# A change to a kernel

A Trainium2 kernel in raw Bass. Each change is traced through the code before it is run; then its result is given, and at the end why.

## The inputs

From the reference program:

~~~python
kernel_name = 'mk_flamingo_gated_d4_seqx_r8_118cc3'
~~~

The reference program's inputs, by name, type and shape:

~~~text
x: float32 [32, 64, 128]
ctx_768: float32 [32, 64, 96]
g_xattn: float32 [4]
g_ffn: float32 [4]
L0_xattn_W_d2v: float32 [128, 96]
L0_xattn_b_d2v: float32 [128]
L0_xattn_W_img: float32 [128, 128]
L0_xattn_b_img: float32 [128]
L0_xattn_W_txt: float32 [128, 128]
L0_xattn_b_txt: float32 [128]
L0_xattn_W_att0: float32 [64, 128]
L0_xattn_b_att0: float32 [64]
L0_xattn_W_att1: float32 [64, 128]
L0_xattn_b_att1: float32 [64]
L0_xattn_W_f1: float32 [512, 256]
L0_xattn_b_f1: float32 [512]
L0_xattn_W_f2: float32 [128, 512]
L0_xattn_b_f2: float32 [128]
L0_ffn_w_gate: float32 [384, 128]
L0_ffn_w_up: float32 [384, 128]
L0_ffn_w_down: float32 [128, 384]
L1_xattn_W_Q: float32 [128, 128]
L1_xattn_W_K: float32 [96, 128]
L1_xattn_W_V: float32 [96, 128]
L1_xattn_W_O: float32 [128, 128]
L1_xattn_ln_lat_g: float32 [128]
L1_xattn_ln_lat_b: float32 [128]
L1_xattn_ln_in_g: float32 [96]
L1_xattn_ln_in_b: float32 [96]
L1_ffn_switch_w: float32 [128, 8]
L1_ffn_switch_b: float32 [8]
L1_ffn_w1: float32 [8, 128, 512]
L1_ffn_b1: float32 [8, 512]
L1_ffn_w2: float32 [8, 512, 128]
L1_ffn_b2: float32 [8, 128]
L2_xattn_Wq: float32 [128, 128]
L2_xattn_bq: float32 [128]
L2_xattn_Wk: float32 [96, 128]
L2_xattn_bk: float32 [128]
L2_xattn_Wv: float32 [96, 128]
L2_xattn_bv: float32 [128]
L2_xattn_Wo: float32 [128, 128]
L2_xattn_bo: float32 [128]
L2_ffn_ln1_g: float32 [128]
L2_ffn_ln1_b: float32 [128]
L2_ffn_attn_w: float32 [128, 128]
L2_ffn_ln2_g: float32 [128]
L2_ffn_ln2_b: float32 [128]
L2_ffn_gate_w: float32 [8, 128]
L2_ffn_gate_proj: float32 [8, 512, 128]
L2_ffn_up_proj: float32 [8, 512, 128]
L2_ffn_down_proj: float32 [8, 128, 512]
L3_xattn_Wq: float32 [128, 1024]
L3_xattn_Wk: float32 [96, 1024]
L3_xattn_Wv: float32 [96, 1024]
L3_xattn_Wo: float32 [1024, 128]
L3_xattn_bo: float32 [128]
L3_ffn_gate_w: float32 [128, 8]
L3_ffn_gate_b: float32 [8]
L3_ffn_w1: float32 [8, 128, 512]
L3_ffn_b1: float32 [8, 512]
L3_ffn_w2: float32 [8, 512, 128]
L3_ffn_b2: float32 [8, 128]
~~~

## The kernel

This version passes the check below. Parts that the changes do not touch are left out, as marked.

~~~python
from contextlib import ExitStack
import numpy as np
import concourse.bass as bass
from concourse import mybir
F32 = mybir.dt.float32
BF16 = mybir.dt.bfloat16
I32 = mybir.dt.int32
U32 = mybir.dt.uint32
ALU = mybir.AluOpType
ACT = mybir.ActivationFunctionType
AX = mybir.AxisListType
RED = bass.bass_isa.ReduceOp
P = 128
B, S, D, C = 32, 64, 128, 96
T = B * S
NT = T // P
NG = B // 4
GT = 4 * S
CH = 512
NC = T // CH
E = 8
F = 512
NF = F // P
I0 = 384
NI = I0 // P
BLK = 32
EPS = 1e-5
TABLE = 14080
ARENA = TABLE + 3 * E * F
MAGIC = 1.5 * 2.0 ** 23
TOPK = {1: 1, 2: 2, 3: 2}
NQ = {l: -(-(TOPK[l] * NT + E - 1) // 4) * 4 for l in TOPK}
QB = {l: sum(NQ[m] for m in TOPK if m < l) for l in TOPK}
HMM = {1: 1, 2: 2, 3: 1}
HB = {l: sum(NQ[m] * HMM[m] for m in TOPK if m < l) for l in TOPK}
KB = {l: sum(TOPK[m] for m in TOPK if m < l) for l in TOPK}
GB = {l: NG * (l - 1) for l in TOPK}
UB = {l: 4 * GB[l] for l in TOPK}
WE = {1: 2 * F + D + NF, 2: 3 * F, 3: 2 * F + D + NF}
UNITS = 4
LAYERS = 4
class Own:
    def __init__(self, eng, sem, default):
        self.eng, self.sem, self.default = eng, sem, default
        self.base, self.n, self.pending = {}, {}, []
    def __call__(self, ins, name=None, by=1):
        name = name or self.default
        ins.then_inc(self.sem(name), by)
        self.add(name, by)
        return ins
    def add(self, name, by):
        self.n[name] = self.n.get(name, 0) + by
        if name not in self.pending:
            self.pending.append(name)
    def wait(self):
        for name in self.pending:
            self.eng.wait_ge(self.sem(name), self.base.get(name, 0) + self.n[name])
        self.pending = []
    def enter(self, i, steps):
        self.outer, self.steps = dict(self.n), steps
        for name, k in steps.items():
            self.base[name] = self.n.get(name, 0) + i * k
            self.n[name] = 0
    def leave(self, turns):
        for name, k in self.steps.items():
            assert self.n[name] == k, (name, self.n[name], k)
            self.n[name] = self.outer.get(name, 0) + turns * k
        self.base, self.pending = {}, list(self.steps)
def flamingo_kernel(nc, a, out, last=2 * LAYERS):
    ctx = ExitStack()
    with ctx:
        def sb(name, shape, dt=F32):
            return ctx.enter_context(nc.sbuf_tensor(name, shape, dt))
        sems = {}
        def sem(name):
            if name not in sems:
                sems[name] = ctx.enter_context(nc.semaphore(name))
            return sems[name]
        ps = ctx.enter_context(nc.psum_tensor("ps", [P, 8, CH], F32))
# ... lines 80 to 85 left out
        before = sb("before", [P, P], BF16)
        onesb = sb("onesb", [P, P], BF16)
        zero = sb("zero", [P, D])
        magic = sb("magic", [P, 1])
# ... lines 90 to 104 left out
        def view(lo, n, p=P):
            return arena[0:p, lo:lo + n]
# ... lines 107 to 109 left out
        w0 = sb("w0", [P, 2144])
        q0 = sb("q0", [P, 2144], BF16)
        q0T = sb("q0T", [P, 17, P], BF16)
        wsum = sb("wsum", [P, 7])
# ... lines 114 to 130 left out
        WIN = {1: P, 2: P, 3: 1024}
        HEADS = {1: 8, 2: 16, 3: 16}
# ... lines 133 to 164 left out
        sorted_x = nc.dram_tensor("sorted_x", (max(NQ.values()) * P, D), F32, kind="Internal").ap()
        sorted_y = nc.dram_tensor("sorted_y", (max(NQ.values()) * P, D), F32, kind="Internal").ap()
        loads = {}
        N_PAR = {}
        block = ctx.enter_context(nc.Block())
        def table(l):
            return view(TABLE, E * WE[l]).rearrange("p (e n) -> p e n", e=E)
# ... lines 172 to 180 left out
        def _(sp):
            def load(dst, src, s):
                loads[s.name] = loads.get(s.name, 0) + 1
                sp.dma_start(dst, src, allow_slow_non_contiguous=True).then_inc(s, 16)
# ... lines 185 to 198 left out
            def col(v):
                return v.rearrange("(p o) -> p o", o=1)
# ... lines 201 to 244 left out
            for l in (1, 2, 3):
# ... lines 246 to 268 left out
                def load_tile(i, s_):
                    rows_ = sorted_x[bass.ds((4 * i + s_) * P, P), :] if not isinstance(i, int) else \
                        sorted_x[(4 * i + s_) * P:(4 * i + s_ + 1) * P, :]
                    sp.dma_start(xq[:, s_, :], rows_).then_inc(sem(f"xq_loaded{s_}"), 16)
                def store_tiles(i):
                    sp.wait_ge(sem("y_taken"), QB[l] + 4 * i + 6)
                    if isinstance(i, int):
                        dst, src = sorted_y[4 * i * P:4 * (i + 1) * P, :], yall[:, 4 * i:4 * i + 4, :]
                    else:
                        dst, src = sorted_y[bass.ds(i * 4 * P, 4 * P), :], yall[:, bass.ds(4 * i, 4), :]
                    sp.dma_start(dst.rearrange("(q p) d -> p q d", p=P), src).then_inc(sem("y_stored"), 16)
# ... lines 280 to 320 left out
        NSUB = {1: 2, 2: 4}
        ctxs = view(0, GT, C)
        def att(l):
            w = WIN[l]
            o = 256
            d = {}
            d["q"] = view(o, w // P * GT).rearrange("p (c t) -> p c t", t=GT)
            o += 2048
            n = 8 if l == 3 else 128 // HEADS[l] and (32 // (P // HEADS[l]))
            d["k"] = view(o, n * GT).rearrange("p (c t) -> p c t", t=GT)
            o += 2048
            if l == 3:
# ... lines 333 to 349 left out
        SCALE = {0: 128.0 ** -0.5, 1: 0.25, 2: 8.0 ** -0.5, 3: 0.125}
        CLAMP = 10000.0 / SCALE[2]
        SQRTS = {"one": 1, "two": 2, "both": 2}
# ... lines 353 to 363 left out
        def _(g):
            own = Own(g, sem, "gp_own")
            own(g.memset(ident[:, :], 0.0))
            own(g.memset(ones[:, :], 1.0))
            own(g.memset(onesb[:, :], 1.0))
            own(g.memset(zero[:, :], 0.0))
            own(g.memset(magic[:, :], MAGIC))
# ... lines 371 to 379 left out
            own(g.affine_select(out=ident[:, :], in_=ident[:, :], compare_op=ALU.not_equal, fill=1.0, base=0,
                                pattern=[[-1, P]], channel_multiplier=1))
            own(g.affine_select(out=before[:, :], in_=onesb[:, :], compare_op=ALU.is_gt, fill=0.0, base=0,
                                pattern=[[1, P]], channel_multiplier=-1))
            own.wait()
            own(g.tensor_copy(identb[:, :], ident[:, :]), "constants")
            def sum_rows():
                g.wait_ge(sem("wsum_ready"), 1)
                g.partition_all_reduce(wtot[:, :], wsum[:, :], P, RED.add).then_inc(sem("wtot_ready"), 1)
# ... lines 389 to 393 left out
            for l in (1, 2, 3):
# ... lines 395 to 401 left out
                with g.Fori(0, NG) as i:
                    g.wait_ge(sem(f"v_mm_{l}"), 4 * i + 4 if l == 3 else i + 1)
                    g.tensor_copy(ctxs[:, :], src[:, bass.ds(i * GT, GT)]).then_inc(sem("ctx_staged"), 1)
                if last < 2 * l + 2:
                    continue
# ... lines 407 to 419 left out
        def _(v):
# ... lines 421 to 423 left out
            def statistics(src, tiles):
                for j in tiles:
                    own(v.bn_stats(bst[:, j, :], src[:, j, :]))
# ... lines 427 to 457 left out
            def scale_from(parts, floor, levels):
                own.wait()
                v.tensor_reduce(amaxp[:, :], parts, AX.X, ALU.max, apply_absolute_value=True).then_inc(sem("amaxp_ready"), 1)
                k_max[0] += 1
                v.wait_ge(sem("amaxg_ready"), k_max[0])
                if floor == 1e-8:
                    own(v.tensor_scalar(iscale[:, :], amaxg[:, :], floor, 1.0 / levels, ALU.max, ALU.mult))
                else:
                    own(v.tensor_scalar(iscale[:, :], amaxg[:, :], 1.0 / levels, floor, ALU.mult, ALU.max))
                own.wait()
                own(v.reciprocal(irecip[:, :], iscale[:, :]))
                own.wait()
            def quantise(dst, src, scratch):
                own(v.tensor_scalar(scratch, src, irecip[:, 0:1], MAGIC, ALU.mult, ALU.add))
                own.wait()
                own(v.tensor_scalar(dst, scratch, MAGIC, None, ALU.subtract))
            def out_scale(i, w):
                own(v.tensor_tensor(oscale[:, i:i + 1], iscale[:, :], wscale[:, w:w + 1], ALU.mult))
# ... lines 476 to 493 left out
            for i, (_, lo, n) in enumerate(W0):
                own(v.tensor_scalar(rnd[:, 0:n], w0[:, lo:lo + n], wnhalf[:, i:i + 1], None, ALU.is_lt))
                own.wait()
                own(v.scalar_tensor_tensor(q0[:, lo:lo + n], w0[:, lo:lo + n], whalf[:, i:i + 1], rnd[:, 0:n],
                                           ALU.is_gt, ALU.subtract))
                own.wait()
# ... lines 500 to 535 left out
            def chunk_maxima(buf, name, base=0, n=NC):
                for c in range(n):
                    v.wait_ge(sem(name), base + c + 1)
                    own(v.tensor_reduce(amax[:, c:c + 1], buf(c), AX.X, ALU.max, apply_absolute_value=True))
# ... lines 540 to 617 left out
            def add_tiles(name, scalar, banks=(0, 1), base=0):
                for c in range(NC):
                    v.wait_ge(sem(name), c + 1)
                    own(v.scalar_tensor_tensor(x[:, 4 * c:4 * c + 4, :],
                                               ps[:, banks[c % len(banks)], :].rearrange("p (j d) -> p j d", d=D), scalar,
                                               x[:, 4 * c:4 * c + 4, :], ALU.mult, ALU.add), name + "_used")
                    own.wait()
                    if c < NC - 1:
                        statistics(x, range(4 * c, 4 * c + 4))
                own.wait()
            add_tiles("f2_mm", oscale[:, 2:3])
            def finish():
                own.wait()
                v.sem_inc(sem("x_final"), 1)
# ... lines 632 to 638 left out
            def requantise(buf, name=None, rounded=0):
                if rounded:
                    v.wait_ge(sem("rounded"), rounded)
                else:
                    own(v.tensor_scalar(buf, buf, irecip[:, 0:1], MAGIC, ALU.mult, ALU.add))
                    own.wait()
                own(v.tensor_scalar(buf, buf, MAGIC, iscale[:, 0:1], ALU.subtract, ALU.mult), name)
# ... lines 646 to 671 left out
            for f in range(NI):
                requantise(gate0[:, f, :], None, f and NI - 1 + f)
                own.wait()
                own(v.tensor_tensor(gate0[:, f, :], gate0[:, f, :], up0[:, f, :], ALU.mult))
# ... lines 676 to 679 left out
            for f in range(NI):
                requantise(gate0[:, f, :], "o_ready", f and 2 * (NI - 1) + f)
            add_tiles("down_mm", gates[:, 4:5], banks=(0, 1, 2, 3))
            if last == 2:
                return finish()
            def attention(l):
# ... lines 686 to 693 left out
                def scores(i, u):
                    n = 2 * sub
                    s_ = ps[:, u % 2, 0:w].rearrange("p (n s) -> p n s", s=S)
                    p_ = t["p"][:, u, 0:w].rearrange("p (n s) -> p n s", s=S)
                    v.wait_ge(sem("s_mm"), UNITS * i + (UB[l] + u + 1))
                    if l == 2:
                        own(v.tensor_scalar(p_, s_, CLAMP, -CLAMP, ALU.min, ALU.max))
                        own.wait()
                        s_ = p_
                    own(v.tensor_reduce(t["max"][:, u, 0:n], s_, AX.X, ALU.max))
                    own.wait()
                    own(v.tensor_tensor(p_, s_, t["max"][:, u, 0:n].unsqueeze(2).to_broadcast([P, n, S]),
                                        ALU.subtract), f"s_sub_{l}")
                def weigh(i, u):
                    n = 2 * sub
                    p_ = t["p"][:, u, 0:w].rearrange("p (n s) -> p n s", s=S)
                    v.wait_ge(sem("s_exp"), UNITS * i + (UB[l] + u + 1))
                    own(v.tensor_reduce(t["sum"][:, u, 0:n], p_, AX.X, ALU.add))
                    own.wait()
                    own(v.reciprocal(t["rec"][:, u, 0:n], t["sum"][:, u, 0:n]))
                    own.wait()
                    v.tensor_tensor(p_, p_, t["rec"][:, u, 0:n].unsqueeze(2).to_broadcast([P, n, S]),
                                    ALU.mult).then_inc(sem("prob"), 1)
                def keys(i):
                    if l != 3:
# ... lines 719 to 725 left out
                        for j in range(n_k):
                            own(v.tensor_scalar(t["k"][:, j, :], ps[:, 7, 0:GT],
                                                bqk[:, 1:2] if l == 2 else 0.0, headmask[l][:, j:j + 1],
                                                ALU.add, ALU.mult), f"k_ready_{l}")
                    else:
                        for j in range(4):
                            v.wait_ge(sem(f"k_mm_{l}"), 4 * i + (j + 1))
                            own(v.tensor_copy(t["k"][:, 2 * j:2 * j + 2, :],
                                              ps[:, 6 + j % 2, :].rearrange("p (c t) -> p c t", t=GT)),
                                f"k_ready_{l}")
                def outputs(i, quartet):
                    v.wait_ge(sem(f"av_mm_{l}"), 2 * i + (quartet + 1))
                    o_ = t["o"].rearrange("p (k h c s) -> p k h c s", k=8, h=2, c=2)
                    for hh in range(2):
                        own(v.tensor_copy(o_[:, 4 * quartet:4 * quartet + 4, hh, 1, :],
                                          ps[:, 5, :].rearrange("p (k h s) -> p k h s", k=4, h=2)[:, :, hh, :]),
                            f"o_half_{l}")
                def add_group(i):
                    v.wait_ge(sem("att_mm"), i + (GB[l] + 1))
                    xg = x[:, 2 * i:2 * i + 2, :] if isinstance(i, int) else x[:, bass.ds(2 * i, 2), :]
                    own(v.scalar_tensor_tensor(xg, ps[:, 6, 0:GT].rearrange("p (j d) -> p j d", d=D), gates[:, l:l + 1],
                                               xg, ALU.mult, ALU.add), f"x_added_{l}")
                def group(i, first=False, more=True):
                    weigh(i, 1)
                    scores(i, 2)
                    if not first:
                        add_group(i - 1)
                    weigh(i, 2)
                    scores(i, 3)
                    if more:
                        keys(i + 1)
                    weigh(i, 3)
                    if l == 3:
                        outputs(i, 0)
                    if more:
                        scores(i + 1, 0)
                        weigh(i + 1, 0)
                        scores(i + 1, 1)
                    if l == 3:
                        outputs(i, 1)
                    if not first:
                        def tile(q, h):
                            return q[:, 2 * (i - 1) + h, :] if isinstance(i, int) else \
                                q[:, bass.ds(2 * (i - 1) + h, 1), :].rearrange("p o d -> p (o d)")
                        own.wait()
                        for h in range(2):
                            own(v.bn_stats(tile(bst, h), tile(x, h)))
# ... lines 773 to 799 left out
            def one_hot(dst, val, vmax):
                bc = lambda q: q[:, :].unsqueeze(2).to_broadcast([P, NT, E])
                own(v.tensor_reduce(vmax[:, :], val[:, :, :], AX.X, ALU.max))
                own.wait()
                own(v.tensor_tensor(dst[:, :, :], val[:, :, :], bc(vmax), ALU.is_equal))
                own.wait()
                own(v.tensor_tensor(dst[:, :, :], dst[:, :, :], rank[:, :].unsqueeze(1).to_broadcast([P, NT, E]), ALU.mult))
                own.wait()
                own(v.tensor_reduce(v3[:, :], dst[:, :, :], AX.X, ALU.max))
                own.wait()
                own(v.tensor_tensor(dst[:, :, :], dst[:, :, :], bc(v3), ALU.is_equal))
                own.wait()
            def experts(l):
# ... lines 813 to 880 left out
                def stage(i, s_):
                    e = v.value_load(expert_of[0:1, 4 * i + s_:4 * i + s_ + 1] if isinstance(i, int) else
                                     expert_of[0:1, bass.ds(4 * i + s_, 1)], min_val=0, max_val=E - 1)
                    if not (isinstance(i, int) and 4 * i + s_ < 4):
                        v.wait_ge(sem("y_mm"), 4 * i + (QB[l] + s_ - 3))
                        v.wait_ge(sem("y_taken"), 4 * i + (QB[l] + s_ - 1))
                    v.tensor_copy(wst[:, s_ % 4, 0:WE[l]].unsqueeze(1), table(l)[:, bass.ds(e, 1), :]
                                  ).then_inc(sem("w_staged"), 1)
                def take_output(i, s_):
                    v.wait_ge(sem("y_mm"), 4 * i + (QB[l] + s_ + 1))
                    y = yall[:, 4 * i + s_, :] if isinstance(i, int) else \
                        yall[:, bass.ds(4 * i + s_, 1), :].rearrange("p o d -> p (o d)")
                    src = ps[:, 4 + s_ % 2, 0:P]
                    if l == 2:
                        ins = v.tensor_copy(y, src)
                    else:
                        ins = v.tensor_tensor(y, src, wst[:, s_ % 4, 2 * F:2 * F + D], ALU.add)
                    ins.then_inc(sem("y_taken"), 1)
                def turn(i, first=False, final=False):
                    for s_ in range(4):
                        if not (final and s_ >= 2):
                            stage(i, s_ + 2)
                        if l == 2:
                            v.wait_ge(sem("h_mm"), 8 * i + (HB[l] + 2 * s_ + 2))
                            v.wait_ge(sem("silu_ready"), 4 * i + (s_ + 1))
                            v.tensor_tensor(hT[:, s_ % 2, :, :].rearrange("p f t -> p (f t)"), sg[:, s_ % 2, :], ps[:, 2 + s_ % 2, :], ALU.mult
                                            ).then_inc(sem("gated_ready"), 1)
                        if not (first and s_ == 0):
                            take_output(i, s_ - 1)
                v.wait_ge(sem("loaded_experts"), 16 * N_PAR[l])
# ... lines 911 to 954 left out
        def _(s):
# ... lines 956 to 959 left out
            def fetch_table(fn):
                s.activation(idle[:, k_idle[0]:k_idle[0] + 1], ident[:, 0:1], fn)
                k_idle[0] += 1
            def deviations(kind="one"):
                fetch_table(ACT.Sqrt)
                for _ in range(SQRTS[kind]):
                    k_norm[0] += 1
                    s.wait_ge(sem("var_ready"), k_norm[0])
                    s.activation(st2[:, :], st1[:, :], ACT.Sqrt).then_inc(sem("sd_ready"), 1)
            def to_feature(dst, w=P, g=None, b=None):
                m = m_tr[0]
                for c in range(NC):
                    s.wait_ge(sem("norm_T"), NC * m + c + 1)
                    o, i_ = dst[0:w, CH * c:CH * c + CH], ps[0:w, c % 2, :]
                    if g is None:
                        ins = s.copy(o, i_)
                    else:
                        ins = s.activation(o, i_, ACT.Identity, bias=b, scale=g)
                    ins.then_inc(sem("norm_feature"), 1)
                m_tr[0] += 1
# ... lines 980 to 1003 left out
            def linear(base, name, dst, sc, bi, banks=4):
                for c in range(NC):
                    s.wait_ge(sem("lin0"), base + c + 1)
                    s.activation(dst[:, CH * c:CH * c + CH], ps[:, 4 + c, :], ACT.Identity, bias=bias0[:, bi:bi + 1],
                                 scale=oscale[:, sc:sc + 1]).then_inc(sem(name), 1)
# ... lines 1009 to 1046 left out
            for w, buf in ((0, gate0), (1, up0)):
                for n in range(NI * NC):
                    f, c = n // NC, n % NC
                    s.wait_ge(sem("gu_mm"), NI * NC * w + n + 1)
                    s.copy(buf[:, f, CH * c:CH * c + CH], ps[:, n % 4, :]).then_inc(sem("gu_ready"), 1)
                    if w == 1 and c == NC - 1:
                        s.wait_ge(sem("gu_quant"), f + 1)
                        own(s.activation(sig0[:, f, :], gate0[:, f, :], ACT.Sigmoid))
# ... lines 1055 to 1064 left out
            def attention(l):
# ... lines 1066 to 1068 left out
                def expo(i, u):
                    s.wait_ge(sem(f"s_sub_{l}"), UNITS * i + (u + 3))
                    p_ = t["p"][:, u, 0:w]
                    s.activation(p_, p_, ACT.Exp, scale=SCALE[l]).then_inc(sem("s_exp"), 1)
                def probT(i, u):
                    s.wait_ge(sem("pT_mm"), UNITS * i + (UB[l] + u + 1))
                    s.copy(t["pt"][:, u % 2, 0:sub, :], ps[:, 2 + u % 2, 0:sub * P].rearrange("p (h n) -> p h n", n=P)
                           ).then_inc(sem("pT_ready"), 1)
                def queries(i):
                    if l == 3:
                        for j in range(4):
                            s.wait_ge(sem(f"q_mm_{l}"), 4 * i + (j + 1))
                            s.copy(t["q"][:, 2 * j:2 * j + 2, :], ps[:, 6 + j % 2, :].rearrange("p (c t) -> p c t", t=GT)
                                   ).then_inc(sem(f"q_ready_{l}"), 1)
                        return
                    s.wait_ge(sem(f"q_mm_{l}"), i + 1)
                    if l == 2:
                        ins = s.activation(t["q"][:, 0, :], ps[:, 6, 0:GT], ACT.Identity, bias=bqk[:, 0:1])
                        ins.then_inc(sem(f"q_ready_{l}"), 1)
                        s.wait_ge(sem(f"k_mm_{l}"), i + 1)
                        s.activation(t["ot"], ps[:, 7, 0:GT], ACT.Identity, bias=bqk[:, 1:2]).then_inc(sem("k_biased"), 1)
                        return
                    else:
                        ins = s.copy(t["q"][:, 0, :], ps[:, 6, 0:GT])
                    ins.then_inc(sem(f"q_ready_{l}"), 1)
                def values(i):
                    if l == 3:
                        for j in range(4):
                            s.wait_ge(sem(f"v_mm_{l}"), 4 * i + (j + 5))
                            s.copy(t["v"][:, j // 2, 512 * (j % 2):512 * (j % 2) + 512], ps[:, 7 - j % 2, :]
                                   ).then_inc(sem(f"v_ready_{l}"), 1)
                        return
                    s.wait_ge(sem(f"v_mm_{l}"), i + 2)
                    dh = P // HEADS[l]
                    for c in range(2):
                        r = slice(64 * c, 64 * c + 64)
                        ins = s.copy(t["v_own"][r, :, :, 32 * c:32 * c + dh],
                                     ps[r, 7, 0:GT].rearrange("p (b j d) -> p b j d", b=8, d=dh))
                    ins.then_inc(sem(f"v_ready_{l}"), 1)
                def outputs(i, quartet):
                    s.wait_ge(sem(f"av_mm_{l}"), 2 * i + (quartet + 1))
                    o_ = t["o"].rearrange("p (k h c s) -> p k h c s", k=8, h=2, c=2)
                    for hh in range(2):
                        s.copy(o_[:, 4 * quartet:4 * quartet + 4, hh, 0, :],
                               ps[:, 4, :].rearrange("p (k h s) -> p k h s", k=4, h=2)[:, :, hh, :]
                               ).then_inc(sem(f"o_other_{l}"), 1)
                def narrow(i, u):
                    if l == 3:
                        return
                    s.wait_ge(sem(f"av_mm_{l}"), UNITS * i + (u + 1))
                    for c in range(2):
                        ins = s.copy(t["o"][32 * u:32 * u + 32, 0:GT].rearrange("p (h c s) -> p h c s", h=2, c=2)[:, :, c, :],
                                     ps[32 * c:32 * c + 32, 4 + u % 2, 0:P].rearrange("p (h s) -> p h s", h=2))
                    ins.then_inc(sem(f"o_other_{l}"), 1)
                def group(i, more):
                    if l != 3:
                        expo(i, 1)
                    values(i)
                    if l == 3:
                        expo(i, 1)
                    probT(i, 0)
                    expo(i, 2)
                    narrow(i, 0)
                    probT(i, 1)
                    if more:
                        queries(i + 1)
                    expo(i, 3)
                    narrow(i, 1)
                    probT(i, 2)
                    if l == 3:
                        outputs(i, 0)
                    if more:
                        expo(i + 1, 0)
                    narrow(i, 2)
                    probT(i, 3)
                    narrow(i, 3)
                    if l == 3:
                        outputs(i, 1)
# ... lines 1147 to 1155 left out
            def experts(l):
# ... lines 1157 to 1168 left out
                def operand(i, s_):
                    s.wait_ge(sem("xq_T"), 4 * i + (QB[l] + s_ + 1))
                    o, src = xqT[:, s_ % 2, :], ps[:, 6 + s_ % 2, 0:P]
                    if l == 2:
                        ins = s.activation(o, src, ACT.Identity, bias=lng[:, 7:8], scale=lng[:, 6:7])
                    else:
                        ins = s.copy(o, src)
                    ins.then_inc(sem("xqT_ready"), 1)
                def hidden(i, s_):
                    if l == 2:
                        s.wait_ge(sem("h_mm"), 8 * i + (HB[l] + 2 * s_ + 1))
                        s.activation(sg[:, s_ % 2, :], ps[:, s_ % 2, :], ACT.Silu).then_inc(sem("silu_ready"), 1)
                        return
                    b1 = wst[:, s_ % 4, 2 * F + D:2 * F + D + NF]
                    s.wait_ge(sem("h_mm"), 4 * i + (HB[l] + s_ + 1))
                    for f in range(NF):
                        s.activation(hT[:, s_ % 2, f, :], ps[:, s_ % 2, P * f:P * f + P], fn, bias=b1[:, f:f + 1]
                                     ).then_inc(sem("hidden_ready"), 1)
# ... lines 1187 to 1189 left out
                def turn(i, final=False):
                    for s_ in range(4):
                        if not (final and s_ == 3):
                            operand(i, s_ + 1)
                        hidden(i, s_)
# ... lines 1195 to 1198 left out
                deviations("two" if l == 1 else "one")
                if l == 1:
                    to_feature(xnT, g=lng[:, 0:1], b=lng[:, 1:2])
                else:
                    to_feature(xnT)
                attention(l)
                if last == 2 * l + 1:
                    return
                if l == 2:
                    deviations("both")
                    to_feature(xnT, g=lng[:, 4:5], b=lng[:, 5:6])
                    s.wait_ge(sem("prep2_T"), 1)
                    s.copy(attwT[:, :], ps[:, 7, 0:P])
                    s.copy(gw[2][:, :], ps[:, 7, P:P + E]).then_inc(sem("prep2_ready"), 1)
                    deviations()
                    s.wait_ge(sem("attw_mm"), NC)
                    to_feature(xnT, g=lng[:, 6:7], b=lng[:, 7:8])
                else:
                    deviations()
                    to_feature(xnT)
                experts(l)
                if last == 2 * l + 2:
                    return
        @block.tensor
        def _(t_):
            pe = t_
            m_tr = [0]
            k_norm = [0]
            def tiles_T(src, w, wait, feature):
                m = m_tr[0]
                for c in range(NC):
                    if c >= 2:
                        pe.wait_ge(sem("norm_feature"), feature + c - 1)
                    for k in range(4):
                        j = 4 * c + k
                        if wait:
                            pe.wait_ge(sem("norm_ready"), NT * k_norm[0] + j + 1)
                        ins = pe.transpose(ps[0:w, c % 2, P * k:P * k + P], src[:, j, :], ident[:, :])
                    ins.then_inc(sem("norm_T"), 1)
                m_tr[0] += 1
                if wait:
                    k_norm[0] += 1
            pe.wait_ge(sem("constants"), 1)
            pe.wait_ge(sem("q0_ready"), 1)
            for n in range(17):
                src = q0[:, 0:96] if n == 0 else q0[:, 96 + 128 * (n - 1):96 + 128 * n]
                o = ps[0:src.shape[1], n // 8, :].bitcast(BF16)[:, P * (n % 8):P * (n % 8) + P]
                ins = pe.transpose(o, src, identb[:, :])
                if n % 8 == 7 or n == 16:
                    ins.then_inc(sem("q0_T"), 1)
            pe.wait_ge(sem("wff_ready"), 1)
            for n in range(9):
                ins = pe.transpose(ps[:, 3 + n // 4, P * (n % 4):P * (n % 4) + P], wff[:, n, :], ident[:, :])
                if n % 4 == 3 or n == 8:
                    ins.then_inc(sem("wff_T"), 1)
            pe.wait_ge(sem("loaded_ctx"), 16)
            pe.wait_ge(sem("q0T_ready"), 3)
            tiles_T(ctok, C, False, 0)
            def bf_tiles_T(src, w, name):
                for j in range(NT):
                    o = ps[0:w, 2 + j // 8, :].bitcast(BF16)[:, P * (j % 8):P * (j % 8) + P]
                    ins = pe.transpose(o, src[:, j, :], identb[:, :])
                    if j % 8 == 7:
                        ins.then_inc(sem(name), 1)
            pe.wait_ge(sem("qctx_ready"), 1)
            bf_tiles_T(qctx, C, "qctx_T")
            pe.wait_ge(sem("qctxT_ready"), 2)
            pe.wait_ge(sem("wffT_ready"), 3)
            for c in range(NC):
                pe.matmul(ps[:, 4 + c, :], q0T[0:C, 0, :], qT[0:C, CH * c:CH * c + CH], start=True, stop=True
                          ).then_inc(sem("lin0"), 1)
            pe.wait_ge(sem("norm_feature"), NC)
            for c in range(NC):
                if c >= 2:
                    pe.wait_ge(sem("norm_feature"), NC + 2 * (c - 1))
                for k in range(4):
                    j = 4 * c + k
                    pe.wait_ge(sem("norm_ready"), j + 1)
                    ins = pe.transpose(ps[0:C, c % 2, P * k:P * k + P], xh[:, j, 0:C], ident[:, :])
                ins.then_inc(sem("norm_T"), 1)
            m_tr[0] = 2
            k_norm[0] = 2
            pe.wait_ge(sem("qtok_ready"), 1)
            bf_tiles_T(qtok, D, "qtok_T")
            pe.wait_ge(sem("qtokT_ready"), 2)
            pe.wait_ge(sem("act0_ready"), NC)
            for c in range(NC):
                pe.matmul(ps[:, 4 + c, :], q0T[:, 2, :], qT[:, CH * c:CH * c + CH], start=True, stop=True
                          ).then_inc(sem("lin0"), 1)
            pe.wait_ge(sem("fused0_ready"), NC)
            pe.wait_ge(sem("qT_ready"), 1)
            for c in range(NC):
                pe.matmul(ps[:, 4 + c, :], q0T[:, 1, :], qT[:, CH * c:CH * c + CH], start=True, stop=True
                          ).then_inc(sem("lin0"), 1)
            pe.wait_ge(sem("act0_ready"), 3 * NC)
            pe.wait_ge(sem("qT_ready"), 2)
            for r in range(2):
                for c in range(NC):
                    if r:
                        pe.wait_ge(sem("kT_ready"), c + 1)
                    pe.matmul(ps[:, c, :], q0T[:, 3 + r, :], qT[:, CH * c:CH * c + CH], start=True, stop=True
                              ).then_inc(sem("lin0"), 1)
                for c in range(NC):
                    if r:
                        pe.wait_ge(sem("ktok_ready"), c + 1)
                    for k in range(4):
                        j = 4 * c + k
                        ins = pe.matmul(ps[:, 4 + c, P * k:P * k + P], qT[:, P * j:P * j + P], q0T[:, 3 + r, :],
                                        start=True, stop=True)
                    ins.then_inc(sem("ktok_mm"), 1)
            pe.wait_ge(sem("kT_ready"), 2 * NC)
            pe.wait_ge(sem("ktok_ready"), 2 * NC)
            for r in range(2):
                if r:
                    pe.wait_ge(sem("fused_ready"), 4)
                for g in range(NG):
                    for c in range(2):
                        for hh in range(2):
                            b = 4 * g + 2 * hh + c
                            n = 2 * (g % 4) + c
                            ins = pe.matmul(ps[64 * hh:64 * hh + 64, g // 4, S * n:S * n + S],
                                            fused[:, S * b:S * b + S], kT[r][:, S * b:S * b + S], start=True, stop=True)
                    if g % 4 == 3:
                        ins.then_inc(sem("s0_mm"), 1)
                for u in range(2):
                    pe.wait_ge(sem("s0_prob"), 2 * r + u + 1)
                    for g in range(4):
                        ins = pe.transpose(ps[:, 2 + u, P * g:P * g + P], prob[:, 512 * u + P * g:512 * u + P * g + P],
                                           ident[:, :])
                    ins.then_inc(sem("pT0_mm"), 1)
                for u in range(2):
                    pe.wait_ge(sem("probT0_ready"), 2 * r + u + 1)
                    for c in range(2):
                        for g in range(4):
                            for hh in range(2):
                                j = 2 * (4 * u + g) + hh
                                n = 2 * g + hh
                                ins = pe.matmul(ps[:, 4 + 2 * u + c, S * n:S * n + S],
                                                ktok[r][64 * c:64 * c + 64, j, :],
                                                probT[64 * c:64 * c + 64, 4 * u + g, 64 * hh:64 * hh + 64],
                                                start=True, stop=True)
                        ins.then_inc(sem("av0_mm"), 1)
            pe.wait_ge(sem("qT_ready"), 3)
            for n in range(NF * NC):
                f, c = n // NC, n % NC
                if n >= 4:
                    pe.wait_ge(sem("h0_ready"), n - 3)
                pe.matmul(ps[:, n % 4, :], q0T[:, 5 + 2 * f, :], qT[:, CH * c:CH * c + CH], start=True, stop=False)
                pe.matmul(ps[:, n % 4, :], q0T[:, 6 + 2 * f, :],
                          qavg[:, 8 * c:8 * c + 8].unsqueeze(2).to_broadcast([P, 8, S]),
                          start=False, stop=True).then_inc(sem("f1_mm"), 1)
            def token_products(name, n, lhsT, rhs):
                for c in range(NC):
                    if c >= 2:
                        pe.wait_ge(sem(name + "_used"), c - 1)
                    for k in range(4):
                        j = 4 * c + k
                        for f in range(n):
                            ins = pe.matmul(ps[:, c % 2, P * k:P * k + P], lhsT(f, j), rhs(f), start=(f == 0),
                                            stop=(f == n - 1))
                    ins.then_inc(sem(name), 1)
            pe.wait_ge(sem("qh_ready"), NF)
            pe.wait_ge(sem("h0_ready"), NF * NC)
            token_products("f2_mm", NF, lambda f, j: qh[:, f, P * j:P * j + P], lambda f: q0T[:, 13 + f, :])
            if last == 1:
                return
            pe.wait_ge(sem("xq_ready"), 1)
            feature = [3 * NC]
            def norm_T():
                tiles_T(xh, D, True, feature[0])
                feature[0] += NC
                pe.wait_ge(sem("norm_feature"), feature[0])
            norm_T()
            for w in range(2):
                for n in range(NI * NC):
                    f, c = n // NC, n % NC
                    if n + w >= 4 or w:
                        pe.wait_ge(sem("gu_ready"), NI * NC * w + n - 3)
                    pe.matmul(ps[:, n % 4, :], wffT[:, 3 * w + f, :], xnT[:, CH * c:CH * c + CH], start=True, stop=True
                              ).then_inc(sem("gu_mm"), 1)
            for f in range(NI):
                pe.wait_ge(sem("o_ready"), f + 1)
                for c in range(NC):
                    for k in range(4):
                        j = 4 * c + k
                        ins = pe.matmul(ps[:, c, P * k:P * k + P], gate0[:, f, P * j:P * j + P], wffT[:, 6 + f, :],
                                        start=(f == 0 and k == 0), stop=(f == NI - 1 and k == 3))
                    if f == NI - 1:
                        ins.then_inc(sem("down_mm"), 1)
            if last == 2:
                return
            def attention(l):
                t = att(l)
                d = WIN[l] // HEADS[l]
                sub = 4 if l != 1 else 2
                nkk = {1: 2, 2: 4, 3: 4}[l]
                def apart():
                    pe.sem_inc(sem("waited"), 1)
                def at_group(src, i):
                    return src[:, i * GT:i * GT + GT] if isinstance(i, int) else src[:, bass.ds(i * GT, GT)]
                def queries_keys(i):
                    xg = at_group(xnT, i)
                    cg = at_group(ctxnT if l == 1 else ctxT, i)
                    if not (isinstance(i, int) and i == 0):
                        pe.wait_ge(sem(f"x_added_{l}"), i)
                    if l != 3:
                        pe.matmul(ps[:, 6, 0:GT], wq[l][:, :], xg, start=True, stop=True).then_inc(sem(f"q_mm_{l}"), 1)
                        pe.matmul(ps[:, 7, 0:GT], wk[l][:, :], cg, start=True, stop=True).then_inc(sem(f"k_mm_{l}"), 1)
                        return
                    for j in range(4):
                        if j >= 2:
                            pe.wait_ge(sem(f"q_ready_{l}"), 4 * i + (j - 1))
                        for k in range(2):
                            n = 2 * j + k
                            ins = pe.matmul(ps[:, 6 + j % 2, GT * k:GT * k + GT], wq[l][:, P * n:P * n + P], xg,
                                            start=True, stop=True)
                        ins.then_inc(sem(f"q_mm_{l}"), 1)
                    for j in range(4):
                        if j < 2:
                            pe.wait_ge(sem(f"q_ready_{l}"), 4 * i + (j + 3))
                        else:
                            pe.wait_ge(sem(f"k_ready_{l}"), 4 * i + (j - 1))
                        for k in range(2):
                            n = 2 * j + k
                            ins = pe.matmul(ps[:, 6 + j % 2, GT * k:GT * k + GT], wk[l][:, P * n:P * n + P], cg,
                                            start=True, stop=True)
                        ins.then_inc(sem(f"k_mm_{l}"), 1)
                def value_rows(i):
                    pe.wait_ge(sem("ctx_staged"), i + (GB[l] + 1))
                    if l != 3:
                        for hh in range(2):
                            o = ps[:, 7, P * hh:P * hh + P]
                            ins = pe.matmul(o, ctxs[:, P * hh:P * hh + P], wv[l][:, :], start=True, stop=True)
                        ins.then_inc(sem(f"v_mm_{l}"), 1)
                        return
                    for j in range(4):
                        if j > 1:
                            pe.wait_ge(sem(f"v_ready_{l}"), 4 * i + (j - 1))
                        hh, half = j // 2, j % 2
                        pe.matmul(ps[:, 7 - j % 2, :], ctxs[:, P * hh:P * hh + P], wv[l][:, 512 * half:512 * half + 512],
                                  start=True, stop=True).then_inc(sem(f"v_mm_{l}"), 1)
                def scores(i, u):
                    pe.wait_ge(sem(f"s_sub_{l}"), UNITS * i + (u + 1))
                    if u == 0:
                        pe.wait_ge(sem(f"q_ready_{l}"), (4 if l == 3 else 1) * (i + 1))
                        pe.wait_ge(sem(f"k_ready_{l}"), nkk * (i + 1))
                    apart()
                    for c in range(2):
                        for hh in range(2):
                            lo = S * (2 * hh + c)
                            if l != 3:
                                r = 32 * u
                                o = ps[64 * hh:64 * hh + 64, u % 2, 0:2 * sub * S]
                                ins = pe.matmul(o.rearrange("p (h c s) -> p h c s", c=2, s=S)[:, :, c, :], t["q"][r:r + 32, 0, lo:lo + S],
                                                t["k"][r:r + 32, :, lo:lo + S], start=True, stop=True)
                            else:
                                r = 64 * (u % 2)
                                for k in range(4):
                                    ch = 4 * (u // 2) + k
                                    ins = pe.matmul(ps[64 * hh:64 * hh + 64, u % 2, S * (2 * k + c):S * (2 * k + c) + S],
                                                    t["q"][r:r + 64, ch, lo:lo + S], t["k"][r:r + 64, ch, lo:lo + S],
                                                    start=True, stop=True)
                    ins.then_inc(sem("s_mm"), 1)
                def turn(i, u):
                    pe.wait_ge(sem("prob"), UNITS * i + (UB[l] + u + 1))
                    for k in range(sub):
                        ins = pe.transpose(ps[:, 2 + u % 2, P * k:P * k + P], t["p"][:, u, P * k:P * k + P], ident[:, :])
                    ins.then_inc(sem("pT_mm"), 1)
                def values(i, u):
                    pe.wait_ge(sem("pT_ready"), UNITS * i + (UB[l] + u + 1))
                    if l != 3:
                        pe.wait_ge(sem(f"o_other_{l}"), UNITS * i + (u + 1))
                        for hh in range(2):
                            for k in range(sub):
                                ins = pe.matmul(ps[0:64, 4 + u % 2, S * hh:S * hh + S],
                                                t["v"][:, 4 * hh + u, 64 * k:64 * k + 64],
                                                t["pt"][:, u % 2, k, S * hh:S * hh + S], start=(k == 0), stop=(k == sub - 1))
                        ins.then_inc(sem(f"av_mm_{l}"), 1)
                        return
                    apart()
                    for c in range(2):
                        r = 64 * c
                        for hh in range(2):
                            for k in range(sub):
                                pt = t["pt"][r:r + 64, u % 2, k, 64 * hh:64 * hh + 64]
                                h = 2 * (4 * (u // 2) + k) + u % 2
                                q = 64 * (u % 2)
                                o = ps[q:q + 64, 4 + c, P * k + S * hh:P * k + S * hh + S]
                                ins = pe.matmul(o, t["v"][r:r + 64, hh, d * h:d * h + d], pt, start=True, stop=True)
                    if u % 2:
                        ins.then_inc(sem(f"av_mm_{l}"), 1)
                def project_out(i):
                    if l != 3:
                        pe.wait_ge(sem(f"o_other_{l}"), UNITS * i + 6)
                    else:
                        pe.wait_ge(sem(f"o_half_{l}"), 4 * i + 4)
                        pe.wait_ge(sem(f"o_other_{l}"), 4 * i + 4)
                    for hh in range(2):
                        o = ps[:, 6, P * hh:P * hh + P]
                        n = WIN[l] // P
                        for k in range(n):
                            lt = t["o"][:, P * hh:P * hh + P] if l != 3 else \
                                t["o"].rearrange("p (k n) -> p k n", k=8)[:, k, P * hh:P * hh + P]
                            ins = pe.matmul(o, lt, wo[l][:, k, :], start=(k == 0), stop=(k == n - 1))
                    ins.then_inc(sem("att_mm"), 1)
                def group(i, first=False, more=True):
                    value_rows(i)
                    scores(i, 2)
                    turn(i, 0)
                    pe.wait_ge(sem(f"v_ready_{l}"), 4 * i + 4 if l == 3 else i + 1)
                    if not first:
                        project_out(i - 1)
                    values(i, 0)
                    turn(i, 1)
                    scores(i, 3)
                    if more:
                        queries_keys(i + 1)
                    values(i, 1)
                    turn(i, 2)
                    if more:
                        scores(i + 1, 0)
                    if l == 3:
                        pe.wait_ge(sem(f"o_half_{l}"), 4 * i + 2)
                        pe.wait_ge(sem(f"o_other_{l}"), 4 * i + 2)
                    values(i, 2)
                    turn(i, 3)
                    if more:
                        scores(i + 1, 1)
                    values(i, 3)
                pe.nop().then_inc(sem(f"v_mm_{l}"), 4 if l == 3 else 1)
                if l > 1:
                    if l == 2:
                        pe.wait_ge(sem("bvs_ready"), 1)
                        pe.matmul(ps[:, 4, 0:P], bvs[:, :], wo[2][:, 0, :], start=True, stop=False)
                    pe.matmul(ps[:, 4, 0:P], ones[:, :], rows[:, l - 2, :], start=(l == 3), stop=True
                              ).then_inc(sem("offset_mm"), 1)
                queries_keys(0)
                scores(0, 0)
                scores(0, 1)
                if l > 1:
                    pe.wait_ge(sem("offset_ready"), l - 1)
                group(0, first=True)
                with pe.Fori(1, NG - 1) as i:
                    group(i)
                group(NG - 1, more=False)
                project_out(NG - 1)
            def experts(l):
                for j in range(NT):
                    o = ps[:, 7, E * j:E * j + E]
                    ins = pe.matmul(o, xnT[:, P * j:P * j + P], gw[l][:, :], start=True, stop=True)
                ins.then_inc(sem("logits"), 1)
                pe.wait_ge(sem("choice_ready"), l)
                w = NT * E
                pe.matmul(ps[:, 6, 0:w], before[:, :], ohb[:, :], start=True, stop=False)
                for j in range(1, NT):
                    pe.matmul(ps[:, 6, E * j:w], onesb[:, :], ohb[:, 0:w - E * j], start=False, stop=(j == NT - 1))
                for j in range(NT):
                    ins = pe.matmul(ps[:, 5, 0:E], onesb[:, :], ohb[:, E * j:E * j + E], start=(j == 0), stop=(j == NT - 1))
                ins.then_inc(sem("places_mm"), 1)
                if l == 2:
                    t = table(l)
                    pe.wait_ge(sem("loaded_experts"), 16 * N_PAR[l])
                    for n in range(3 * E):
                        if n >= 4:
                            pe.wait_ge(sem("wexpT_ready"), n - 3)
                        for f in range(NF):
                            lo = F * (n % 3) + P * f
                            ins = pe.transpose(ps[:, n % 4, P * f:P * f + P], t[:, n // 3, lo:lo + P], ident[:, :])
                        ins.then_inc(sem("wexp_T"), 1)
                    pe.wait_ge(sem("wexpT_ready"), 3 * E)
                def load_T(i, s_):
                    pe.wait_ge(sem(f"xq_loaded{s_ % 4}"), 16 * (i + (QB[l] // 4 + s_ // 4 + 1)))
                    pe.transpose(ps[:, 6 + s_ % 2, 0:P], xq[:, s_ % 4, :], ident[:, :]).then_inc(sem("xq_T"), 1)
                def hidden(i, s_):
                    pe.wait_ge(sem("xqT_ready"), 4 * i + (QB[l] + s_ + 1))
                    pe.wait_ge(sem("w_staged"), 4 * i + (QB[l] + s_ + 1))
                    for m in range(2 if l == 2 else 1):
                        for f in range(NF):
                            lo = F * m + P * f
                            ins = pe.matmul(ps[:, 2 * m + s_ % 2, P * f:P * f + P], wst[:, s_ % 4, lo:lo + P],
                                            xqT[:, s_ % 2, :], start=True, stop=True)
                        ins.then_inc(sem("h_mm"), 1)
                def output(i, s_):
                    pe.wait_ge(sem("y_taken"), 4 * i + (QB[l] + s_ + 1))
                    if l == 2:
                        pe.wait_ge(sem("gated_ready"), 4 * i + (s_ + 1))
                    else:
                        pe.wait_ge(sem("hidden_ready"), 16 * i + (4 * s_ + 4 + (0 if l == 1 else 4 * NQ[1])))
                    lo = 2 * F if l == 2 else F
                    for f in range(NF):
                        ins = pe.matmul(ps[:, 4 + s_ % 2, 0:P], hT[:, s_ % 2, f, :], wst[:, s_ % 4, lo + P * f:lo + P * f + P],
                                        start=(f == 0), stop=(f == NF - 1))
                    ins.then_inc(sem("y_mm"), 1)
                def turn(i, first=False, final=False):
                    for s_ in range(4):
                        if not (final and s_ == 3):
                            load_T(i, s_ + 1)
                        hidden(i, s_)
                        if not (first and s_ == 0):
                            output(i, s_ - 1)
                load_T(0, 0)
                turn(0, first=True)
                turns = NQ[l] // 4
                with pe.Fori(1, turns - 1) as i:
                    turn(i)
                turn(turns - 1, final=True)
                output(turns - 1, 3)
            for l in (1, 2, 3):
                norm_T()
                attention(l)
                if last == 2 * l + 1:
                    return
                norm_T()
                if l == 2:
                    pe.transpose(ps[:, 7, 0:P], attw[:, :], ident[:, :])
                    pe.transpose(ps[:, 7, P:P + E], gwn[:, :], ident[0:E, 0:E]).then_inc(sem("prep2_T"), 1)
                    pe.wait_ge(sem("prep2_ready"), 1)
                    for c in range(NC):
                        if c >= 2:
                            pe.wait_ge(sem("hres_ready"), c - 1)
                        for k in range(4):
                            j = 4 * c + k
                            ins = pe.matmul(ps[:, 4 + c % 2, P * k:P * k + P], xnT[:, P * j:P * j + P], attwT[:, :],
                                            start=True, stop=True)
                        ins.then_inc(sem("attw_mm"), 1)
                    norm_T()
                experts(l)
                if last == 2 * l + 2:
                    return
_OUTS = [((B, S, D), "float32")]
def kernel(**inputs):
    import numpy as _np
    import concourse.bacc as _bacc
    from concourse import mybir as _mybir
    from concourse.bass_utils import run_bass_kernel_spmd as _run
    nc = _bacc.Bacc("TRN2", target_bir_lowering=False, num_devices=1)
    arrays, args = {}, {}
    for name, value in inputs.items():
        arr = _np.ascontiguousarray(value)
        arrays[f"in_{name}"] = arr
        args[name] = nc.dram_tensor(f"in_{name}", arr.shape, _mybir.dt.from_np(arr.dtype), kind="ExternalInput").ap()
    shape, dtype = _OUTS[0]
    out = nc.dram_tensor("out_0", shape, _mybir.dt.from_np(_np.dtype(dtype)), kind="ExternalOutput").ap()
    flamingo_kernel(nc, args, out)
    r = _run(nc, [arrays], core_ids=[0])
    return r.results[0]["out_0"]
~~~

## The check

Each version is built for the chip and then run in the instruction-level simulator with its race detector on. The run must end, and the outputs must be finite and agree with the reference within bounds. A version can fail by a data race, a semaphore race, a deadlock, NaN or inf, wrong values, a read of memory that it has not written, or a refusal by the build. The simulator fills memory that was never written with NaN and refuses most reads of bytes that still belong to an earlier tile. The race detector takes semaphore waits and drains, with what follows from them, as order. Queue order serves between TensorE's matmuls and transposes, except in the row-tile case below; on another engine it does not order a compute instruction's write after an earlier compute instruction's read, whatever the distance. It also counts as data races, when nothing orders them, two engines on one PSUM bank and 32-partition quadrant, reads included; two matmuls from different row tiles of one tiling mode into one bank and quadrant; and two Pool instructions in which different Q7 cores both read or both write the same 16 partitions, the cores being counted from each operand's start partition. A wait on an engine's compute instruction covers its earlier compute instructions. Most reads of SBUF or PSUM bytes last written under another tensor's name are refused, padding included.

## Change 1, to the kernel above

~~~diff
--- before.py
+++ after.py
@@ -1396,6 +1396,9 @@
                     pe.sem_inc(sem("waited"), 1)
                 def at_group(src, i):
                     return src[:, i * GT:i * GT + GT] if isinstance(i, int) else src[:, bass.ds(i * GT, GT)]
+                def dense(bank, n):
+                    for _ in range(n):
+                        pe.matmul(ps[:, bank, GT:2 * GT], onesb[:, :], q0[:, 0:GT], start=True, stop=True)
                 def queries_keys(i):
                     xg = at_group(xnT, i)
                     cg = at_group(ctxnT if l == 1 else ctxT, i)
@@ -1460,6 +1463,8 @@
                                                     start=True, stop=True)
                     ins.then_inc(sem("s_mm"), 1)
                 def turn(i, u):
+                    if l == 1:
+                        dense(2 + u % 2, 30 if isinstance(i, int) and i == u == 0 else 3)
                     pe.wait_ge(sem("prob"), UNITS * i + (UB[l] + u + 1))
                     for k in range(sub):
                         ins = pe.transpose(ps[:, 2 + u % 2, P * k:P * k + P], t["p"][:, u, P * k:P * k + P], ident[:, :])
~~~

### Trace

1. Hunks.
- Hunk 1: new helper `dense(bank, n)`: n matmuls into `ps[:, bank, GT:2 * GT]` (fp32 columns 256..511, 128 partitions), stationary `onesb` [128,128] bf16, moving `q0[:, 0:GT]` [128,256] bf16, `start=True, stop=True`. No semaphore.
- Hunk 2: PE `turn(i, u)` calls `dense(2 + u % 2, 30 or 3)` for l == 1, ahead of `pe.wait_ge(sem("prob"), ...)`. Banks 2 and 3.

2. Operands. Both inputs are bf16 in SBUF with K = 128; the output is 256 fp32 columns inside one bank, starting at partition 0. Legal. `isinstance(i, int)` is tested first, so `i == u == 0` is never evaluated on a loop register. No space is added.

3. Writers of the new reads. `onesb` is written by `g.memset(onesb...)`, followed by `own.wait()` and the `"constants"` increment, and PE has `pe.wait_ge(sem("constants"), 1)`. `q0` is its own tensor, written by VectorE in the `W0` loop; PE waits on `q0_ready` and transposes `q0[:, 0:96]`, `96:224`, `224:352`, so columns 0..255 are written under that name. No later writer is printed.

4. Data. For l = 1, `sub = 2`: transposes write columns 0..255 of the bank and `probT` reads `0:sub * P` = 0..255. The dummy columns 256..511 are disjoint. The Trainium skill, "PSUM — Partial Sum Buffer", states that a first matmul clears written-bits over the bank, not data. No accumulation group is open in banks 2 and 3 during attention. Values stay intact, so the question is the bank rule.

5. Who else touches banks 2 and 3? ScalarE `probT(i, u)` reads `ps[:, 2 + u % 2, ...]` on all four quadrants after `pT_mm`, then increments `pT_ready`. The same skill page warns that a TensorE write and a ScalarE read of one bank and quadrant collide even at disjoint columns. The dummy in `turn(i, u)` therefore needs order against `probT` of unit u−2 (before it) and unit u (after it). It now precedes the `prob` wait, so that wait gives it nothing.

6. After: `probT(i, u)` waits `pT_mm >= 4i + u + 1` (UB[1] = 0), incremented by the last transpose of the same `turn`, issued after the dummies. A wait on an engine's compute instruction covers its earlier compute instructions.

7. Before, group 0. PE order: `turn(0,0)`, `values(0,0)`, `turn(0,1)`, `values(0,1)`, `turn(0,2)`, `values(0,2)`, `turn(0,3)`, `values(0,3)`. `values(i, u)` opens with `pe.wait_ge(sem("pT_ready"), UNITS * i + (UB[l] + u + 1))`.
- `turn(0,2)`, bank 2: earlier reader `probT(0,0)` raises `pT_ready` to 1; PE already waited for 1 and 2.
- `turn(0,3)`, bank 3: reader `probT(0,1)` gives 2; PE waited for 3. The `probT(0,2)` read is on bank 2 and complete as well.
- `turn(0,1)`: first use of bank 3 in attention, see step 9.

8. Middle and last. i = 3: `turn(3,0)` on bank 2 needs `probT(2,2)`, value 11; `values(2,3)` waited for 12. `turn(3,1)` on bank 3 needs 12; `values(3,0)` waited for 13. i = 7 (NG = 8): `turn(7,0)` needs 27, has 28; `turn(7,3)` needs 30, `values(7,2)` waited for 31. Each dummy sits behind the wait for unit u−1, which covers u−2.

9. First touches: do readers from layer 0 still hold banks 2 and 3 when the 30 dummies start? The last printed ones are VectorE `add_tiles("down_mm", ..., banks=(0, 1, 2, 3))` and ScalarE's `gu` copies from `n % 4`. `scores(0, 2)` precedes `turn(0,0)` and waits `s_sub_1 >= 3`. `expo(i, u)` waits for `u + 3`, so the count carries an offset of 2 and 3 is VectorE's subtract of `scores(0, 0)`, later than `add_tiles` on that engine. `norm_T` waits on `norm_feature`, incremented by ScalarE copies later than the `gu` copies. Both readers are covered. The prologues of the VectorE and ScalarE `attention` are partly left out; the printed code of both uses banks 0, 1, 4 to 7, apart from `probT`.

10. PE neighbours, row tiles. `turn(0,0)` follows `scores(0,2)`: 32-row tile at partition 64, writing bank `u % 2` = 0. Other dummies follow `values` (banks 4, 5), `scores(i+1, 0)` (bank 0) or `scores(i, 2)`. In attention, the only PE writes to banks 2 and 3 are full-array transposes and dummies, all from row 0, so queue order serves.

11. Later users. The layer-1 `experts` printed code uses banks 0, 1, 4 to 7; layer 2 has no dummies and its `pT_mm` waits cover them. No wait or increment changes, so no cycle or semaphore race arises.

12. Weighing. No fault was found. The riskiest new access is the dummy write to bank `2 + u % 2` ahead of the `prob` wait, against ScalarE's `probT` read; the `pT_ready` wait in the preceding `values` closes it. The forecast is a pass.

Verdict before the run: it passes the check (chance of passing: 88 in 100).

### Result

The version passed the check. It also gave the right result on a Trainium2 chip.

## Why change 1 passed

A near version failed with a data race:

~~~text
PsumBankConflict: PSUM bank conflict (core 0): Activation READ(ps) and the earlier PE WRITE(ps) both use PSUM bank 7, partitions 0-31, and nothing orders them: the earlier instruction is PE instruction #532 and engine Activation is only synchronized with PE instructions through #526.
Prior Instruction I-5924 :  PE Matmult out=[dt.float32@ps_set+3840:[[4096, 128], [1, 256]]] in=[dt.bfloat16@q0_set:[[2144, 128], [1, 256]], dt.bfloat16@onesb_set:[[128, 128], [1, 128]]] start_tensor_calc=True stop_tensor_calc=True tile_size=(128, 128) tile_position=(0, 0) 
[cut]
~~~

From that version to this one:

~~~diff
--- before.py
+++ after.py
@@ -1397,8 +1397,7 @@
                 def at_group(src, i):
                     return src[:, i * GT:i * GT + GT] if isinstance(i, int) else src[:, bass.ds(i * GT, GT)]
-                def dense(n):
-                    if l == 1:
-                        for _ in range(n):
-                            pe.matmul(ps[:, 7, GT:2 * GT], onesb[:, :], q0[:, 0:GT], start=True, stop=True)
+                def dense(bank, n):
+                    for _ in range(n):
+                        pe.matmul(ps[:, bank, GT:2 * GT], onesb[:, :], q0[:, 0:GT], start=True, stop=True)
                 def queries_keys(i):
                     xg = at_group(xnT, i)
@@ -1465,4 +1464,6 @@
                     ins.then_inc(sem("s_mm"), 1)
                 def turn(i, u):
+                    if l == 1:
+                        dense(2 + u % 2, 30 if isinstance(i, int) and i == u == 0 else 3)
                     pe.wait_ge(sem("prob"), UNITS * i + (UB[l] + u + 1))
                     for k in range(sub):
@@ -1509,5 +1510,4 @@
                     value_rows(i)
                     scores(i, 2)
-                    dense(2)
                     turn(i, 0)
                     pe.wait_ge(sem(f"v_ready_{l}"), 4 * i + 4 if l == 3 else i + 1)
@@ -1515,5 +1515,4 @@
                         project_out(i - 1)
                     values(i, 0)
-                    dense(2)
                     turn(i, 1)
                     scores(i, 3)
@@ -1521,5 +1520,4 @@
                         queries_keys(i + 1)
                     values(i, 1)
-                    dense(2)
                     turn(i, 2)
                     if more:
@@ -1529,5 +1527,4 @@
                         pe.wait_ge(sem(f"o_other_{l}"), 4 * i + 2)
                     values(i, 2)
-                    dense(2)
                     turn(i, 3)
                     if more:
@@ -1544,5 +1541,4 @@
                 scores(0, 0)
                 scores(0, 1)
-                dense(28)
                 if l > 1:
                     pe.wait_ge(sem("offset_ready"), l - 1)
~~~

The deciding rule comes from the Trainium skill, "PSUM — Partial Sum Buffer", and the message applies it: a TensorE write and a ScalarE read of one bank and quadrant need order, even at disjoint columns.

The dummies write columns 256..511 of bank `2 + u % 2`, whose columns 0..255 `probT` reads. Two existing waits order them. The reader of the same unit waits on `pT_mm`, raised by transposes issued after the dummies. The reader two units back is covered by the `pT_ready` wait that opens the preceding `values`: `turn(3, 0)` needs 11, and `values(2, 3)` waited for 12.

The near version wrote `ps[:, 7, GT:2 * GT]`; the offset 3840 is 7 × 512 + 256. The pair is the `dense(2)` after `scores(0, 2)` and ScalarE's copy from `ps[r, 7, 0:GT]` in `values`. That copy waits only on the `v_mm` increment of `value_rows`, and PE waits on `v_ready` only after `turn(i, 0)`. Counted from the top of the PE code with `dense(28)` included, the last matmul of `value_rows(0)` is the 526th matmul or transpose; four score matmuls and two dummies then lead to #532.

The same copy is safe here, because PE next writes bank 7 in `queries_keys(i + 1)`, behind the `v_ready` wait. This version also ran correctly on a chip; the near version on a chip: not run.

The trace in hindsight. Steps 5 to 8 decided it, and the values 11/12, 12/13, 27/28 and 30/31 recount correctly.

Step 10 is false in listing "`scores(i+1, 0)` (bank 0)" as a neighbour ahead of a dummy: `values(i, 2)` stands between it and `turn(i, 3)`. The neighbours are `scores(i, 2)` for u = 0 and `values(i, u − 1)` for u = 1 to 3.

Step 9 inferred the offset of 2 on `s_sub_1` from waits; the increment is left out. Step 3 inferred the columns of `q0` from the transposes, since `W0` is left out. The pass settles both doubts for the check.

To carry over. When filler matmuls are aimed at unused columns of a PSUM bank, list every ScalarE and VectorE reader of that bank, whatever its columns. For each reader, find the wait that puts the filler after the previous read and the increment that puts it before the next.
